# A change to a kernel

A Trainium2 kernel in Tile. Each change is traced through the code before it is run; then its result is given, and at the end why.

## The inputs

From the reference program:

~~~python
kernel_name = 'mk_metaformer_d4_conv_nhwc128_228c95'
~~~

The reference program's inputs, by name, type and shape:

~~~text
x: float32 [4, 64, 128, 128]
L0_conv_k_spec: float32 [1, 8, 16, 9, 2]
L0_conv_k_sw: float32 [1, 8]
L0_conv_k_sb: float32 [8]
L0_conv_q_spec: float32 [1, 8, 16, 9, 2]
L0_conv_q_sw: float32 [1, 8]
L0_conv_q_sb: float32 [8]
L0_conv_v_spec: float32 [1, 8, 16, 9, 2]
L0_conv_v_sw: float32 [1, 8]
L0_conv_v_sb: float32 [8]
L0_conv_p_spec: float32 [8, 1, 32, 17, 2]
L0_conv_p_sw: float32 [8, 1]
L0_conv_p_sb: float32 [1]
L0_conv_m1_spec: float32 [1, 1, 32, 17, 2]
L0_conv_m1_sw: float32 [1, 1]
L0_conv_m1_sb: float32 [1]
L0_conv_m2_spec: float32 [1, 1, 32, 17, 2]
L0_conv_m2_sw: float32 [1, 1]
L0_conv_m2_sb: float32 [1]
L0_conv_n1_g: float32 [1]
L0_conv_n1_b: float32 [1]
L0_conv_an_g: float32 [1]
L0_conv_an_b: float32 [1]
L0_conv_n2_g: float32 [1]
L0_conv_n2_b: float32 [1]
L0_conv_mo_g: float32 [1]
L0_conv_mo_b: float32 [1]
L0_ffn_W: float32 [128, 128]
L0_ffn_V: float32 [128, 128]
L0_ffn_gamma: float32 [128]
L0_ffn_beta: float32 [128]
L1_conv_enc_w: float32 [256, 128]
L1_conv_enc_b: float32 [256]
L1_conv_dec_w: float32 [128, 256]
L1_conv_dec_b: float32 [128]
L1_ffn_router_w: float32 [128, 8]
L1_ffn_router_b: float32 [8]
L1_ffn_expert_w: float32 [8, 128, 128]
L1_ffn_expert_b: float32 [8, 128]
L2_conv_ln_g: float32 [64]
L2_conv_ln_b: float32 [64]
L2_conv_in_proj_w: float32 [256, 64]
L2_conv_conv_w: float32 [128, 1, 4]
L2_conv_conv_b: float32 [128]
L2_conv_x_proj_w: float32 [36, 128]
L2_conv_dt_proj_w: float32 [128, 4]
L2_conv_dt_proj_b: float32 [128]
L2_conv_A_log: float32 [128, 16]
L2_conv_D: float32 [128]
L2_conv_out_proj_w: float32 [64, 128]
L2_conv_fc1_w: float32 [512, 128]
L2_conv_fc1_b: float32 [512]
L2_conv_fc2_w: float32 [128, 512]
L2_conv_fc2_b: float32 [128]
L2_ffn_W: float32 [128, 128]
L2_ffn_V: float32 [128, 128]
L2_ffn_gamma: float32 [128]
L2_ffn_beta: float32 [128]
L3_conv_gcn_weight: float32 [1024, 1024]
L3_conv_gcn_bias: float32 [1024]
L3_conv_gcn_q_w: float32 [256, 1024]
L3_conv_gcn_q_b: float32 [256]
L3_conv_gcn_k_w: float32 [256, 1024]
L3_conv_gcn_k_b: float32 [256]
L3_conv_gcn_v_w: float32 [1024, 1024]
L3_conv_gcn_v_b: float32 [1024]
L3_conv_q_w: float32 [256, 1024]
L3_conv_q_b: float32 [256]
L3_conv_k_w: float32 [256, 1024]
L3_conv_k_b: float32 [256]
L3_conv_v_w: float32 [1024, 1024]
L3_conv_v_b: float32 [1024]
L3_ffn_gate_w: float32 [64, 128]
L3_ffn_gate_b: float32 [64]
L3_ffn_weight1: float32 [64, 129, 512]
L3_ffn_weight2: float32 [64, 513, 128]
~~~

## The kernel

This version passes the check below. Parts that the changes do not touch are left out, as marked.

~~~python
import math
from contextlib import ExitStack
import numpy as np
import concourse.bass as bass
import concourse.tile as tile
from concourse import mybir
from concourse.masks import make_identity
F32 = mybir.dt.float32
I32 = mybir.dt.int32
# ... lines 10 to 15 stand in the diff
PSUM = bass.MemoryType.PSUM
DRAM = bass.MemoryType.DRAM
P = 128
B, H, W, C = 4, 64, 128, 128
NI = B * H
class Env:
    def __init__(self, ctx, tc):
        self.tc, self.nc = tc, tc.nc
        nc = self.nc
        pool = ctx.enter_context(tc.tile_pool(name="env", bufs=1))
        self.cells = pool
        self.scratch = ctx.enter_context(tc.tile_pool(name="scratch", bufs=4))
        self.ident = pool.tile([P, P], F32, name="ident")
        make_identity(nc, self.ident)
        self.mean_w = pool.tile([P, P], F32, name="mean_w")
        nc.vector.memset(self.mean_w, 1.0 / P)
        self.eps5 = pool.tile([P, 1], F32, name="eps5")
        nc.vector.memset(self.eps5, 1e-5)
        self.eps6 = pool.tile([P, 1], F32, name="eps6")
        nc.vector.memset(self.eps6, 1e-6)
def rsqrt(env, out, var, eps):
    nc = env.nc
    p, n = out.shape
    v = env.scratch.tile([P, 32], F32, name="rsqrt_v")[0:p, 0:n]
    t = env.scratch.tile([P, 32], F32, name="rsqrt_t")[0:p, 0:n]
    nc.vector.tensor_scalar(v, var, eps[0:p], None, ALU.add)
    nc.scalar.activation(out, v, AF.Sqrt)
    nc.vector.reciprocal(out, out)
# ... lines 44 to 47 left out
def row_stats(env, pool, x, n, tag):
    nc = env.nc
    st = pool.tile([P, n, 6], F32, name=tag + "_st")
    mv = pool.tile([P, n, 2], F32, name=tag + "_mv")
    for j in range(n):
        nc.vector.bn_stats(st[:, j, :], x[:, j, :])
        nc.vector.bn_aggr(mv[:, j, :], st[:, j, :])
    return mv
def layer_norm(env, pool, y, x, n, eps, tag):
    nc = env.nc
    mv = row_stats(env, pool, x, n, tag)
    rs = pool.tile([P, n], F32, name=tag + "_rs")
    rsqrt(env, rs, mv[:, :, 1], eps)
    for j in range(n):
        nc.vector.tensor_scalar(
            y[:, j, :], x[:, j, :], mv[:, j, 0:1], rs[:, j : j + 1], ALU.subtract, ALU.mult
        )
    return mv, rs
def image_stats(env, pool, psum, mv, n, tag):
    nc = env.nc
    mu = pool.tile([P, n], F32, name=tag + "_mu")
    var = pool.tile([P, n], F32, name=tag + "_var")
    d = pool.tile([P, n], F32, name=tag + "_d")
    ps = psum.tile([P, n], F32, name="stat")
    nc.tensor.matmul(ps, env.mean_w, mv[:, :, 0], start=True, stop=True)
    nc.vector.tensor_copy(mu, ps)
    nc.vector.tensor_sub(d, mv[:, :, 0], mu)
    nc.vector.tensor_mul(d, d, d)
    nc.vector.tensor_add(d, d, mv[:, :, 1])
    ps2 = psum.tile([P, n], F32, name="stat")
    nc.tensor.matmul(ps2, env.mean_w, d, start=True, stop=True)
    nc.vector.tensor_copy(var, ps2)
    return mu, var
def l0_constants():
# ... lines 82 to 85 left out
    th = 2 * np.pi * np.outer(n, kx) / 128
    fx = np.concatenate([np.cos(th), -np.sin(th)], 1) / 128
    k64 = np.arange(-32, 32)
    e = np.einsum("hk,wk->wh", np.exp(2j * np.pi * np.outer(np.arange(64), k64) / 64),
# ... lines 90 to 125 left out
def inverse_dft(nc, sb, psum, l1, l2, n, ex, ey, use):
    for t0 in range(0, n, 4):
        pz = psum.tile([34, 4, W], F32, name="pz")
# ... lines 129 to 133 left out
        pi = psum.tile([P, 4, C], F32, name="pi")
# ... lines 135 to 137 left out
def l0_conv(env, x, out, tscr, prm, cst):
    nc, tc = env.nc, env.tc
    KCH = ((0, 11), (11, 22), (22, 32))
    with ExitStack() as ctx:
        cp = ctx.enter_context(tc.tile_pool(name="l0cst", bufs=1))
# ... lines 143 to 166 left out
        low = [cp.tile([32, P, 34], F32, name="l1_%d" % g) for g in range(2)]
        mix = [cp.tile([P, P], F32, name="at2_%d" % g) for g in range(2)]
        with tc.tile_pool(name="l0modes", bufs=1) as mp:
# ... lines 170 to 181 left out
            with tc.tile_pool(name="l0w", bufs=1) as wp:
# ... lines 183 to 210 left out
                t0 = wp.tile([P, 1], F32, name="t0")
                nc.vector.tensor_copy(dc, sc["p_sb"])
                for h in range(8):
# ... lines 214 to 218 left out
                    pr, pi = p[:, :, :, 0], p[:, :, :, 1]
# ... lines 220 to 237 left out
            for g in range(2):
                i0 = g * P
                with ExitStack() as gctx:
# ... lines 241 to 245 left out
                    with tc.tile_pool(name="l0a", bufs=1) as ap, tc.tile_pool(name="l0b", bufs=2) as bp, tc.tile_pool(
# ... lines 247 to 252 left out
                            xt = bp.tile([P, NB, C], F32, name="xt")
# ... lines 254 to 271 left out
                                p1 = psum.tile([P, 192], F32, name="p1")
# ... lines 273 to 276 left out
                                p2 = psum.tile([64, 8, 64], F32, name="p2")
# ... lines 278 to 292 left out
                    with tc.tile_pool(name="l0a", bufs=1) as ap, tc.tile_pool(name="l0b", bufs=2) as bp, tc.tile_pool(
# ... lines 294 to 318 left out
                                pt = psum.tile([96, 3, P], F32, name="p1")
# ... lines 320 to 324 left out
                            psc = psum.tile([P, P], F32, name="p2")
# ... lines 326 to 350 left out
                            pt = psum.tile([P, P], F32, name="p1")
# ... lines 352 to 374 left out
                            pt = psum.tile([32, 4, P], F32, name="p1")
# ... lines 376 to 378 left out
                        pt = psum.tile([P, P], F32, name="p1")
# ... lines 380 to 382 left out
                        pt = psum.tile([P, P], F32, name="p1")
                        nc.tensor.transpose(pt, ah, env.ident)
                        nc.vector.scalar_tensor_tensor(at2, pt, acol, env.ident, ALU.mult, ALU.add)
        for g in range(2):
            i0 = g * P
            with tc.tile_pool(name="l0y", bufs=1) as yp:
                y = yp.tile([P, P, C], F32, name="y")
                with tc.tile_pool(name="l0t", bufs=1) as tp, tc.tile_pool(name="l0tp", bufs=3, space=PSUM) as psum:
# ... lines 391 to 394 left out
                        pm = psum.tile([P, 4, P], F32, name="pm")
# ... lines 396 to 400 left out
def l0_mixer(env, x, out, i0, y, l1, fx, fy, ex, ey, mw, sc):
    nc, tc = env.nc, env.tc
    NB = 16
    with tc.tile_pool(name="l0m", bufs=2) as sb, tc.tile_pool(name="l0s", bufs=2) as sm, tc.tile_pool(
# ... lines 405 to 409 left out
                p1 = psum.tile([P, 8, 64], F32, name="p1", bufs=1)
# ... lines 411 to 415 left out
                p2 = psum.tile([32, 8, 34], F32, name="p2", bufs=1)
# ... lines 417 to 449 left out
            xt = sb.tile([P, NB, C], F32, name="xt")
# ... lines 451 to 506 left out
def rnn_ffn(env, x, out, w, vt, gamma, beta):
    nc, tc = env.nc, env.tc
    T = H * W
    L, NCH = RNN_L, T // RNN_L
    with tc.tile_pool(name="rc", bufs=1) as cp, tc.tile_pool(name="rw", bufs=3) as sb:
        xn = cp.tile([P, B, T], F32, name="xn")
# ... lines 513 to 517 left out
        bt = cp.tile([P, 1], F32, name="bt")
# ... lines 519 to 521 left out
        st = cp.tile([P, NI // 4, 6], F32, name="st")
        bias = cp.tile([P, 1], F32, name="bias")
        start = cp.tile([P, B, NCH], F32, name="start")
        nc.vector.memset(start, 0.0)
        steps = xn.rearrange("p b (k l) -> p b k l", l=L)
        def inputs(psum, stats):
            for i in range(0, NI, 4):
                xt = sb.tile([P, 4, C], F32, name="xt")
                nc.sync.dma_start(xt, x[i : i + 4].rearrange("t w c -> w t c"))
                ln = sb.tile([P, 4, C], F32, name="ln")
# ... lines 532 to 542 left out
        def step(zp, t, prev, put):
            for b in range(0, B, 2):
                z = zp.tile([P, 2, NCH], F32, name="z")
                nc.tensor.matmul(z, wt, steps[:, b : b + 2, :, t], start=True, stop=prev is None)
                if prev is not None:
                    nc.tensor.matmul(z, vt_sb, prev(b), start=False, stop=True)
                put(z, b)
# ... lines 550 to 557 left out
        with tc.tile_pool(name="rp", bufs=2, space=PSUM) as psum:
# ... lines 559 to 562 left out
            mv = cp.tile([P, 2], F32, name="mv")
# ... lines 564 to 574 left out
        with tc.tile_pool(name="rz", bufs=4, space=PSUM) as zp:
# ... lines 576 to 578 left out
                def put(z, b):
                    if t < L - 1:
                        sigmoid(new[:, b : b + 2, :], z)
                    else:
                        sigmoid(start[:, b : b + 2, 1:NCH], z[:, :, 0 : NCH - 1])
# ... lines 584 to 605 left out
        xv = x.rearrange("(b h) w c -> h w b c", b=B)
        ov = out.rearrange("(b h) w c -> h w b c", b=B)
        with tc.tile_pool(name="rt", bufs=3, space=PSUM) as tp:
            for h in range(H):
                xt = sb.tile([P, B, C], F32, name="xt")
# ... lines 611 to 641 left out
def l1_sort(env, dscr, pk):
    nc, tc = env.nc, env.tc
    n = W * W
    with tc.tile_pool(name="sk", bufs=1) as kp, tc.tile_pool(name="st", bufs=3) as sb:
        for g in range(2):
            key = kp.tile([P, n], F32, name="key")
# ... lines 648 to 692 left out
NSORT = 8192
ROW0 = [n * (2 * W - 1 - n) // 2 for n in range(W)]
SEG, TIES = 256, 64
# ... lines 696 to 718 left out
def l1_ranks(env, dscr, pk, masks, tables):
# ... lines 720 to 723 left out
    with ExitStack() as ctx:
        kp = ctx.enter_context(tc.tile_pool(name="sk", bufs=1))
        mp = ctx.enter_context(tc.tile_pool(name="sm", bufs=3))
        sb = ctx.enter_context(tc.tile_pool(name="sb", bufs=2))
        psum = ctx.enter_context(tc.tile_pool(name="sp", bufs=1, space=PSUM))
# ... lines 729 to 742 left out
        first = kp.tile([P, 2], F32, name="first")
# ... lines 744 to 805 left out
            at = sb.tile([P, NSORT // SEG, 8], U32, name="at")
# ... lines 807 to 821 left out
            cp = sb.tile([P, NSORT // SEG, 8], I32, name="cp")
# ... lines 823 to 894 left out
        tiles = [[keys[0], keys[1]], [keys[2], keys[1]]]
# ... lines 896 to 908 left out
        pm = psum.tile([1, P], F32, name="pm")
# ... lines 910 to 921 left out
    yt = sb.tile([P, n, P], F32, name=tag + "T")
# ... lines 923 to 928 left out
def l1_distances(env, x, dscr):
    nc, tc = env.nc, env.tc
    with tc.tile_pool(name="dc", bufs=1) as cp, tc.tile_pool(name="ds", bufs=3) as sb, tc.tile_pool(
        name="dp", bufs=2, space=PSUM
    ) as psum:
# ... lines 934 to 936 left out
        for i in range(0, NI, 4):
            xt = sb.tile([P, 4, C], F32, name="xt")
            nc.sync.dma_start(xt, x[i : i + 4].rearrange("t w c -> w t c"))
            _, xT = normed_transposed(env, sb, psum, xt, 4, env.eps6, "xl")
# ... lines 941 to 947 left out
            pr = psum.tile([P, 4, P], F32, name="pr")
# ... lines 949 to 954 left out
def l1_layer(env, x, out, dscr, pk, masks, cv, ff, tables):
# ... lines 956 to 958 left out
    NB, E = 8, 8
    with tc.tile_pool(name="ec", bufs=1) as cp, tc.tile_pool(name="es", bufs=2) as sb, tc.tile_pool(
        name="ep", bufs=1, space=PSUM
    ) as psum, tc.tile_pool(name="ep2", bufs=2, space=PSUM) as ps2:
# ... lines 963 to 970 left out
        pm = psum.tile([P, C], F32, name="pl")
# ... lines 972 to 977 left out
        pm = psum.tile([P, C], F32, name="pl")
# ... lines 979 to 996 left out
        for i in range(0, NI, NB):
            xt = sb.tile([P, NB, C], F32, name="xt")
# ... lines 999 to 1001 left out
            half = rt.rearrange("p t m -> p (t m)").bitcast(I16).rearrange("p (t m s) -> p t m s", t=NB, s=2)
            above = sb.tile([P, NB, W], F32, name="above")
# ... lines 1004 to 1006 left out
            _, xT = normed_transposed(env, sb, ps2, xt, NB, env.eps6, "xl")
            nc.vector.tensor_add(xt, xt, cst.unsqueeze(1).to_broadcast([P, NB, C]))
            for j0 in range(0, NB, 4):
                pt = ps2.tile([P, 4, P], F32, name="pt")
                for j in range(4):
                    nc.tensor.matmul(pt[:, j, :], env.ident, below_t[:, j0 + j, :], start=True, stop=False)
                    nc.tensor.matmul(pt[:, j, :], above[:, j0 + j, :], env.ident, start=False, stop=True)
                wT = sb.tile([P, 4, P], F32, name="wT")
                nc.scalar.activation(wT, pt, AF.Ln, scale=1.0 / (W * W))
# ... lines 1016 to 1019 left out
                nc.vector.reciprocal(ws, pw)
# ... lines 1021 to 1024 left out
                nc.scalar.copy(v, pv)
                po = ps2.tile([P, 4, C], F32, name="pv")
                for j in range(4):
                    nc.tensor.matmul(po[:, j, :], wT[:, j, :], v[:, j, :], start=True, stop=True)
                for j in range(4):
                    xj = xt[:, j0 + j, :]
                    nc.vector.scalar_tensor_tensor(xj, po[:, j, :], ws[:, j : j + 1], xj, ALU.mult, ALU.add)
            _, xT = normed_transposed(env, sb, ps2, xt, NB, env.eps5, "xl")
# ... lines 1033 to 1036 left out
            nc.vector.tensor_add(e, pl, rb.unsqueeze(1).to_broadcast([P, NB, E]))
            mx = sb.tile([P, NB], F32, name="mx")
            nc.vector.tensor_reduce(mx, e, AX.X, ALU.max)
            nc.vector.tensor_sub(e, e, mx.unsqueeze(2).to_broadcast([P, NB, E]))
            nc.scalar.activation(e, e, AF.Exp)
            sm = sb.tile([P, NB], F32, name="sm")
            nc.vector.tensor_reduce(sm, e, AX.X, ALU.add)
            nc.vector.reciprocal(sm, sm)
            nc.vector.tensor_mul(e, e, sm.unsqueeze(2).to_broadcast([P, NB, E]))
            ei = e.unsqueeze(3).to_broadcast([P, NB, E, E])
            ej = e.unsqueeze(2).to_broadcast([P, NB, E, E])
# ... lines 1048 to 1051 left out
            nc.vector.tensor_mul(eq, eq, below.unsqueeze(1).to_broadcast([P, NB, E, E]))
# ... lines 1053 to 1056 left out
            nc.vector.scalar_tensor_tensor(g, rk, 1.5, e, ALU.is_lt, ALU.mult)
            nc.vector.tensor_reduce(sm, g, AX.X, ALU.add)
            nc.vector.reciprocal(sm, sm)
            nc.vector.tensor_mul(g, g, sm.unsqueeze(2).to_broadcast([P, NB, E]))
            for j0 in range(0, NB, 4):
                pg = psum.tile([E, 4, P], F32, name="pl")
                for j in range(4):
                    nc.tensor.transpose(pg[:, j, :], g[:, j0 + j, :], env.ident)
                gT = sb.tile([E, 4, P], F32, name="gT")
                nc.scalar.copy(gT, pg)
                pb = psum.tile([P, 4, C], F32, name="pb")
                for j in range(4):
                    nc.tensor.matmul(pb[:, j, :], gT[:, j, :], eb8, start=True, stop=True)
                nc.vector.tensor_add(xt[:, j0 : j0 + 4, :], xt[:, j0 : j0 + 4, :], pb)
                for j in range(j0, j0 + 4):
                    xj = xt[:, j, :]
                    for k in range(0, E, 4):
                        pe = ps2.tile([P, 4, C], F32, name="pv")
                        nc.tensor.matmul(pe, xT[:, j, :], ew[:, k : k + 4, :], start=True, stop=True)
                        for q in range(4):
                            nc.vector.scalar_tensor_tensor(
                                xj, pe[:, q, :], g[:, j, k + q : k + q + 1], xj, ALU.mult, ALU.add
                            )
            nc.gpsimd.dma_start(out[i : i + NB].rearrange("t w c -> w t c"), xt)
# ... lines 1081 to 1093 stand in the diff
            nc.sync.dma_start(t, src)
            return t
        half = cp.tile([P, P], F32, name="half")
        nc.vector.memset(half, 0.0)
        for b in range(2):
            nc.vector.memset(half[b * H : b * H + H, b * H : b * H + H], 1.0 / H)
        win = cp.tile([P, 2 * D], F32, name="win")
        lg = cp.tile([P, 1], F32, name="lg")
        lb = cp.tile([P, 1], F32, name="lb")
        for b in range(2):
            s = slice(b * H, b * H + H)
# ... lines 1105 to 1121 stand in the diff
        nc.scalar.activation(am, am, AF.Exp)
        nc.vector.tensor_scalar(am, am, -1.0, None, ALU.mult)
        dd = load("dd", [P, 1], prm["D"].unsqueeze(1))
        wo = load("wo", [P, H], prm["out_proj_wT"])
        f1 = load("f1", [P, F, P], prm["fc1_wT"].rearrange("c (k f) -> c k f", k=F))
# ... lines 1127 to 1248 stand in the diff
    nc.vector.tensor_reduce(m, e, AX.X, ALU.max)
    nc.vector.tensor_scalar(e, e, m, None, ALU.subtract)
    nc.scalar.activation(e, e, AF.Exp)
    nc.vector.tensor_reduce(m, e, AX.X, ALU.add)
    nc.vector.reciprocal(m, m)
    nc.vector.tensor_scalar(e, e, m, None, ALU.mult)
def l3_conv(env, x, out, prm):
    nc, tc = env.nc, env.tc
    PIX, G, KT, O = 1024, 32, 8, 2
    TOP = 2 * G // 3
    with ExitStack() as ctx:
        cp = ctx.enter_context(tc.tile_pool(name="gc", bufs=1))
        xl = [cp.tile([P, W, C], F32, name="xl%d" % g) for g in range(2)]
        gb = [cp.tile([P, P], F32, name="gb%d" % g) for g in range(2)]
        with ExitStack() as mctx:
            mp = mctx.enter_context(tc.tile_pool(name="gm", bufs=1))
            sb = mctx.enter_context(tc.tile_pool(name="gs", bufs=2))
            psum = mctx.enter_context(tc.tile_pool(name="gp", bufs=2, space=PSUM))
            poolT = mp.tile([P, KT, 2 * P], F32, name="poolT")
            for g in range(2):
                pooled = mp.tile([P, PIX], F32, name="pooled")
                for w0 in range(0, W, 4):
                    xw = xl[g][:, w0 : w0 + 4, :]
                    nc.sync.dma_start(xw, x[g * P : g * P + P, w0 : w0 + 4, :])
                    layer_norm(env, sb, xw, xw, 4, env.eps6, "ln")
                    nc.vector.tensor_reduce(
                        pooled[:, w0 * 8 : w0 * 8 + 32], xw.rearrange("p a (q b) -> p q a b", b=4), AX.XY, ALU.add
                    )
                nc.vector.tensor_scalar(pooled, pooled, 1.0 / 16, None, ALU.mult)
                for k in range(0, KT, 4):
                    pt = psum.tile([P, 4, P], F32, name="pa")
                    for j in range(4):
                        nc.tensor.transpose(pt[:, j, :], pooled[:, (k + j) * P : (k + j + 1) * P], env.ident)
                    nc.scalar.copy(poolT[:, k : k + 4, g * P : g * P + P], pt)
            preT = mp.tile([P, KT, P], F32, name="preT")
# ... lines 1284 to 1286 left out
            def column(name, n):
                t = mp.tile([P, n], F32, name=name)
                nc.sync.dma_start(t, prm[name].rearrange("(k p) -> p k", p=P))
                return t
            def weights(name, o0):
                wt = sb.tile([P, KT, O * P], F32, name="w256")
                nc.sync.dma_start(wt, prm[name].rearrange("(k p) o -> p k o", p=P)[:, :, o0 : o0 + O * P])
                return wt
            def project(name, src, n):
                wt = weights(name + "_wT", 0)
                bias = column(name + "_b", O)
                dst = mp.tile([P, O, n], F32, name=name)
                for o in range(O):
                    ps = psum.tile([P, n], F32, name="pa")
                    for k in range(KT):
                        nc.tensor.matmul(
                            ps, wt[:, k, o * P : o * P + P], src[:, k, :], start=(k == 0), stop=(k == KT - 1)
                        )
                    nc.scalar.activation(dst[:, o, :], ps, AF.Identity, bias=bias[:, o : o + 1])
                return dst
            row = mp.tile([P, PIX], F32, name="row")
            q = project("gcn_q", preT, P)
            k_ = project("gcn_k", preT, P)
            pa = psum.tile([P, P], F32, name="pa")
            for o in range(O):
                nc.tensor.matmul(pa, k_[:, o, :], q[:, o, :], start=(o == 0), stop=(o == O - 1))
            adj = mp.tile([P, G], F32, name="adj")
            for b in range(B):
                s = slice(b * G, b * G + G)
                nc.vector.tensor_copy(adj[s], pa[s, s])
            softmax_rows(env, mp, adj, G, "adj_m")
            below = mp.tile([P, PIX], F32, name="pooled").rearrange("p (i j) -> p i j", i=G)
# ... lines 1319 to 1321 left out
            ai = adj.unsqueeze(2).to_broadcast([P, G, G])
# ... lines 1323 to 1344 left out
            pa = psum.tile([P, P], F32, name="pa")
# ... lines 1346 to 1348 left out
            bias = column("gcn_v_b", KT)
            vT = mp.tile([P, KT, P], F32, name="vT")
            for p in range(KT):
                if p % O == 0:
                    wt = weights("gcn_v_wT", p * P)
                ps = psum.tile([P, P], F32, name="pa")
# ... lines 1355 to 1359 left out
            def wide(src, wname):
                for h in range(0, PIX, O * P):
                    wt = weights(wname, h)
                    ps = psum.tile([P, O * P], F32, name="pw")
# ... lines 1364 to 1369 left out
            bias = column("gcn_bias", KT)
            posT = mp.tile([P, KT, P], F32, name="vT")
            for k in range(KT):
                ps = psum.tile([P, P], F32, name="pa")
# ... lines 1374 to 1376 left out
            key = project("k", poolT, 2 * P)
# ... lines 1378 to 1383 left out
            for g in range(2):
                pa = psum.tile([P, P], F32, name="pa")
# ... lines 1386 to 1398 left out
                pa = psum.tile([P, P], F32, name="pa")
# ... lines 1400 to 1402 left out
                for h in range(2):
                    ps = psum.tile([P, 512], F32, name="pw")
# ... lines 1405 to 1410 left out
                pa = psum.tile([P, P], F32, name="pa")
# ... lines 1412 to 1415 left out
        with tc.tile_pool(name="go", bufs=3) as sb, tc.tile_pool(name="gop", bufs=4, space=PSUM) as psum:
            for g in range(2):
                for w0 in range(0, W, 8):
                    xt = sb.tile([P, 8, C], F32, name="xt")
                    nc.sync.dma_start(xt, x[g * P : g * P + P, w0 : w0 + 8, :])
                    for w in range(0, 8, 4):
                        ps = psum.tile([P, 4, C], F32, name="ps")
# ... lines 1423 to 1425 left out
def l3_ffn(env, x, out, prm):
    nc, tc = env.nc, env.tc
    E, K, T, KH = 64, 8, H * W, 4
    rows = x.rearrange("t w c -> (t w) c")
    with ExitStack() as ctx:
        cp = ctx.enter_context(tc.tile_pool(name="xc", bufs=1))
        sb = ctx.enter_context(tc.tile_pool(name="xs", bufs=2))
# ... lines 1433 to 1438 left out
        b1 = cp.tile([P, E, KH], F32, name="b1")
        b2 = cp.tile([P, C], F32, name="b2")
        for b in range(2):
            nc.sync.dma_start(b2[b * E : b * E + E], prm["weight2"][:, KH * P, :])
        with tc.tile_pool(name="xp", bufs=2, space=PSUM) as psum, tc.tile_pool(name="xq", bufs=1) as qp:
# ... lines 1444 to 1446 left out
                pt = psum.tile([P, E], F32, name="ps")
                nc.tensor.transpose(pt, b1r[:, k, :], env.ident[0:E, 0:E])
                nc.vector.tensor_copy(b1[:, :, k], pt)
            for g in range(2):
                lg = prob[g]
                for b in range(2):
                    for h in range(0, H, 4):
                        i = (2 * g + b) * H + h
                        xt = sb.tile([P, 4, C], F32, name="xt")
                        nc.sync.dma_start(xt, x[i : i + 4].rearrange("t w c -> w t c"))
                        _, xT = normed_transposed(env, sb, psum, xt, 4, env.eps5, "xl")
                        ps = psum.tile([E, 4 * P], F32, name="ps")
# ... lines 1459 to 1473 left out
                rest = qp.tile([P, T], F32, name="rest")
                nc.vector.match_replace(rest, top, lg, -1.0)
                nc.vector.scalar_tensor_tensor(lg, rest, 0.0, lg, ALU.is_lt, ALU.mult)
                at = sb.tile([P, K], I32, name="at")
# ... lines 1478 to 1481 left out
                xg = sb.tile([P, K, C], F32, name="xg")
# ... lines 1483 to 1492 left out
                pt = psum.tile([P, P], F32, name="ps")
# ... lines 1494 to 1496 left out
        NE = 4
        with tc.tile_pool(name="xw", bufs=3) as wp, tc.tile_pool(name="xwp", bufs=2, space=PSUM) as psum:
            for e0 in range(0, E, NE):
                w1 = wp.tile([P, NE, KH * P], F32, name="w1")
# ... lines 1501 to 1517 left out
                po = psum.tile([P, NE, B], F32, name="po")
# ... lines 1519 to 1524 left out
        with tc.tile_pool(name="xo", bufs=3) as op, tc.tile_pool(name="xop", bufs=3, space=PSUM) as psum:
# ... lines 1526 to 1537 left out
                            ps = psum.tile([P, 4, C], F32, name="ps")
# ... lines 1539 to 1545 left out
def metaformer(tc, a, out, cst):
    with ExitStack() as ctx:
        env = Env(ctx, tc)
        nc = tc.nc
        dp = ctx.enter_context(tc.tile_pool(name="dram", bufs=1, space=DRAM))
        state = [dp.tile([NI, W, C], F32, name="state%d" % i) for i in range(6)]
# ... lines 1552 to 1563 left out
        f0, f2 = part("L0_ffn_"), part("L2_ffn_")
# ... lines 1565 to 1596 left out
~~~

## The check

Each version is built for the chip and then run in the instruction-level simulator with its race detector on. The run must end, and the outputs must be finite and agree with the reference within bounds. A version can fail by a data race, a semaphore race, a deadlock, NaN or inf, wrong values, a read of memory that it has not written, or a refusal by the build. The simulator fills memory that was never written with NaN and refuses most reads of bytes that still belong to an earlier tile. Tile gives a tile its slot at its first write; tiles of one tag take their slots in the order in which the code first writes them, while other ready work may be reordered; a deadlock over slots is found when the kernel is built.

## Change 1, to the kernel above

~~~diff
--- before.py
+++ after.py
@@ -10,6 +10,7 @@
 U32 = mybir.dt.uint32
 I16 = mybir.dt.int16
 U8 = mybir.dt.uint8
+BF16 = mybir.dt.bfloat16
 AF = mybir.ActivationFunctionType
 ALU = mybir.AluOpType
 AX = mybir.AxisListType
@@ -1081,13 +1082,16 @@
 def l2_conv(env, x, out, prm):
     nc, tc = env.nc, env.tc
     D, S, R, F = 128, 16, 4, 4
-    NW = 4
+    NW, N = 4, 2 * S
     L = NW * C
+    HG = 4
+    LAG = 4
+    T = 2 * S
     with ExitStack() as ctx:
         cp = ctx.enter_context(tc.tile_pool(name="mc", bufs=1))
         sb = ctx.enter_context(tc.tile_pool(name="ms", bufs=2))
-        psum = ctx.enter_context(tc.tile_pool(name="mp", bufs=2, space=PSUM))
-        pbc = ctx.enter_context(tc.tile_pool(name="mb", bufs=3, space=PSUM))
+        pa = ctx.enter_context(tc.tile_pool(name="mp", bufs=2, space=PSUM))
+        pB = ctx.enter_context(tc.tile_pool(name="mb", bufs=2, space=PSUM))
         p1 = ctx.enter_context(tc.tile_pool(name="m1", bufs=1, space=PSUM))
         def load(name, shape, src):
             t = cp.tile(shape, F32, name=name)
@@ -1105,17 +1109,35 @@
             nc.sync.dma_start(win[s], prm["in_proj_wT"])
             nc.sync.dma_start(lg[s], prm["ln_g"].unsqueeze(1))
             nc.sync.dma_start(lb[s], prm["ln_b"].unsqueeze(1))
-        pb = psum.tile([P, 2], F32, name="pa")
+        pb = pa.tile([P, 2], F32, name="pa")
         for k in range(2):
             nc.tensor.matmul(pb[:, k : k + 1], win[0:H, k * D : k * D + D], lb[0:H], start=True, stop=True)
         bin_ = cp.tile([P, 2], F32, name="bin")
         nc.vector.tensor_copy(bin_, pb)
-        nc.vector.tensor_scalar(win, win, lg, None, ALU.mult)
+        nc.vector.tensor_scalar(win, win, lg, -1.0, ALU.mult, ALU.mult)
         cw = load("cw", [P, 4], prm["conv_w"].rearrange("d o k -> d (o k)"))
         cb = load("cb", [P, 1], prm["conv_b"].unsqueeze(1))
-        xp = load("xp", [P, R + 2 * S], prm["x_proj_wT"])
-        xr = cp.tile([P, 2 * S, P], F32, name="xr")
-        nc.vector.tensor_copy(xr, xp[:, R:].unsqueeze(2).to_broadcast([P, 2 * S, P]))
+        cwb = cp.tile([P, 4, P], F32, name="cwb")
+        nc.vector.tensor_copy(cwb, cw.unsqueeze(2).to_broadcast([P, 4, P]))
+        wconv = cp.tile([P, 4, D], F32, name="wconv")
+        for k in range(4):
+            pc = pa.tile([P, D], F32, name="pa")
+            nc.tensor.matmul(pc, cwb[:, k, :], env.ident, start=True, stop=True)
+            nc.vector.tensor_mul(wconv[:, k, :], win[:, 0:D], pc)
+        csum = cp.tile([P, 4], F32, name="csum")
+        nc.vector.tensor_copy(csum[:, 0:1], cw[:, 0:1])
+        for k in range(1, 4):
+            nc.vector.tensor_add(csum[:, k : k + 1], csum[:, k - 1 : k], cw[:, k : k + 1])
+        nc.vector.tensor_scalar(csum, csum, bin_[:, 0:1], None, ALU.mult)
+        nc.vector.tensor_add(cb, cb, csum[:, 3:4])
+        xp = cp.tile([P, 3 * N + R], F32, name="xp")
+        for k in range(3):
+            nc.sync.dma_start(xp[:, k * N : k * N + N], prm["x_proj_wT"][:, R:])
+        nc.sync.dma_start(xp[:, 3 * N :], prm["x_proj_wT"][:, 0:R])
+        pick = cp.tile([3 * N, N, P], BF16, name="pick")
+        for k in range(3):
+            q = slice(k * N, k * N + N)
+            nc.vector.tensor_copy(pick[q], env.ident[q, q].unsqueeze(2).to_broadcast([N, N, P]))
         dtw = load("dtw", [R, D], prm["dt_proj_wT"])
         dtb = load("dtb", [P, 1], prm["dt_proj_b"].unsqueeze(1))
         am = load("am", [P, S], prm["A_log"])
@@ -1127,122 +1149,294 @@
         b1 = load("b1", [P, F], prm["fc1_b"].rearrange("(k f) -> f k", k=F))
         f2 = load("f2", [P, F, C], prm["fc2_wT"].rearrange("(k f) c -> f k c", k=F))
         b2 = load("b2", [P, C], prm["fc2_b"].partition_broadcast(P))
+        minus1 = cp.tile([P, 1], F32, name="minus1")
+        nc.vector.memset(minus1, -1.0)
         state = [cp.tile([P, S], F32, name="state%d" % b) for b in range(2)]
-        for g in range(2):
+        chunks = [(g, w0) for g in range(2) for w0 in range(0, W, NW)]
+        boxes = [{} for _ in chunks]
+        turns = {}
+        def at(turn, *steps):
+            turns.setdefault(turn, []).extend(steps)
+        def base_table():
+            nc.scalar.preload_act_table_set("natural_log_exp_and_others")
+        def tile_of(box, key, shape, name=None, bufs=2, dt=F32, pool=None):
+            box[key] = (pool or sb).tile(shape, dt, name=name or key, bufs=bufs)
+            return box[key]
+        def norm(n, t0):
+            g, w0 = chunks[n]
+            x_ = boxes[n]
             xg = x[g * P : g * P + P]
-            last = [None, None]
-            for w0 in range(0, W, NW):
-                xt = sb.tile([P, NW, C], F32, name="xt")
-                nc.sync.dma_start(xt, xg[:, w0 : w0 + NW, :])
-                xc = sb.tile([P, NW, C], F32, name="xc")
-                layer_norm(env, sb, xc, xt, NW, env.eps6, "ln")
-                xn = xc.rearrange("p w c -> p (w c)")
-                pm = psum.tile([P, L], F32, name="pa")
-                nc.tensor.matmul(pm, half, xn, start=True, stop=True)
-                nc.vector.tensor_sub(xn, xn, pm)
-                sq = sb.tile([P, L], F32, name="sq")
-                nc.scalar.activation(sq, xn, AF.Square)
-                pm = psum.tile([P, L], F32, name="pa")
-                nc.tensor.matmul(pm, half, sq, start=True, stop=True)
-                v = sb.tile([P, L], F32, name="v")
-                nc.vector.tensor_scalar(v, pm, env.eps5, None, ALU.add)
-                nc.scalar.activation(sq, v, AF.Sqrt)
-                nc.vector.reciprocal(sq, sq)
-                t = sb.tile([P, L], F32, name="t")
-                nc.vector.tensor_mul(t, sq, sq)
-                nc.vector.tensor_mul(t, t, v)
-                nc.vector.tensor_scalar(t, t, -0.5, 1.5, ALU.mult, ALU.add)
-                nc.vector.tensor_mul(xn, xn, sq)
-                nc.vector.tensor_mul(xn, xn, t)
+            def start():
+                nc.sync.dma_start(tile_of(x_, "xt", [P, NW, C]), xg[:, w0 : w0 + NW, :])
+                tile_of(x_, "st", [P, NW, 6])
+                tile_of(x_, "mv", [P, NW, 2])
+            def stats(js):
+                for j in js:
+                    nc.vector.bn_stats(x_["st"][:, j, :], x_["xt"][:, j, :])
+                    nc.vector.bn_aggr(x_["mv"][:, j, :], x_["st"][:, j, :])
+            def var():
+                nc.vector.tensor_scalar(tile_of(x_, "v4", [P, NW]), x_["mv"][:, :, 1], env.eps6, None, ALU.add)
+            def root():
+                rs = tile_of(x_, "rs4", [P, NW])
+                nc.scalar.activation(rs, x_["v4"], AF.Ln)
+                nc.scalar.activation(rs, rs, AF.Exp, scale=-0.5)
+            def scale(js):
+                rs = x_["rs4"]
+                if 0 in js:
+                    t4, v4 = tile_of(x_, "t4", [P, NW]), x_["v4"]
+                    nc.vector.scalar_tensor_tensor(t4, rs, -0.5, rs, ALU.mult, ALU.mult)
+                    nc.vector.tensor_mul(t4, t4, v4)
+                    nc.vector.scalar_tensor_tensor(rs, t4, 1.5, rs, ALU.add, ALU.mult)
+                    tile_of(x_, "xn", [P, 3 + L], bufs=3)
+                for j in js:
+                    nc.vector.tensor_scalar(
+                        x_["xn"][:, 3 + j * C : 3 + j * C + C], x_["xt"][:, j, :], x_["mv"][:, j, 0:1],
+                        rs[:, j : j + 1], ALU.subtract, ALU.mult,
+                    )
+            def mean():
+                nc.tensor.matmul(tile_of(x_, "pm", [P, L], "pn", 1, pool=p1), half, x_["xn"][:, 3:], start=True, stop=True)
+            def centre():
+                nc.vector.tensor_sub(x_["xn"][:, 3:], x_["xn"][:, 3:], x_["pm"])
+            def square():
+                nc.scalar.activation(tile_of(x_, "sq", [P, L], bufs=1), x_["xn"][:, 3:], AF.Square)
+            def mean2():
+                nc.tensor.matmul(tile_of(x_, "pm", [P, L], "pn", 1, pool=p1), half, x_["sq"], start=True, stop=True)
+            def log():
+                nc.scalar.activation(tile_of(x_, "v", [P, L], bufs=1), x_["pm"], AF.Identity, bias=env.eps5)
+                nc.scalar.activation(tile_of(x_, "rs", [P, L], bufs=1), x_["v"], AF.Ln)
+            def exp():
+                nc.scalar.activation(x_["rs"], x_["rs"], AF.Exp, scale=-0.5)
+                nc.scalar.activation(tile_of(x_, "r2", [P, L], bufs=1), x_["rs"], AF.Square, scale=math.sqrt(0.5))
+            def newton1():
+                nc.gpsimd.tensor_tensor(x_["r2"], x_["r2"], x_["v"], ALU.mult)
+            def newton2():
+                nc.vector.scalar_tensor_tensor(x_["rs"], x_["r2"], -1.5, x_["rs"], ALU.add, ALU.mult)
+            def done():
+                xn = x_["xn"]
+                if w0 == 0:
+                    nc.gpsimd.memset(xn[:, 0:3], 0.0)
+                else:
+                    nc.gpsimd.tensor_copy(xn[:, 0:3], boxes[n - 1]["xn"][:, L : L + 3])
+                nc.gpsimd.tensor_tensor(xn[:, 3:], xn[:, 3:], x_["rs"], ALU.mult)
+            at(t0, start)
+            at(t0 + 14, lambda: stats((0, 1)))
+            at(t0 + 15, lambda: stats((2, 3)), var)
+            at(t0 + 17, root)
+            at(t0 + 18, lambda: scale((0, 1)))
+            at(t0 + 19, lambda: scale((2, 3)))
+            at(t0 + 20, mean)
+            at(t0 + 21, centre)
+            at(t0 + 22, square)
+            at(t0 + 23, mean2)
+            at(t0 + 24, log)
+            at(t0 + 25, exp)
+            at(t0 + 26, newton1)
+            at(t0 + 28, newton2)
+            at(t0 + 29, done)
+        def project(n, t0):
+            g, w0 = chunks[n]
+            x_ = boxes[n]
+            def load_res():
+                xg = x[g * P : g * P + P]
+                for b in range(2):
+                    res = tile_of(x_, "res%d" % b, [P, NW // 2, C], bufs=3)
+                    xv = xg[b * H : b * H + H].rearrange("h (q s) c -> s h q c", s=2)
+                    for s in range(2):
+                        nc.sync.dma_start(res[s * H : s * H + H], xv[s, :, w0 // 2 : w0 // 2 + NW // 2, :])
+            def conv(b):
+                hs = slice(b * H, b * H + H)
+                pc = tile_of(x_, "pc%d" % b, [P, L], "pa", pool=pa)
+                for k in range(4):
+                    nc.tensor.matmul(pc, wconv[hs, k, :], x_["xn"][hs, k : k + L], start=(k == 0), stop=(k == 3))
+                if w0 == 0:
+                    for t in range(3):
+                        nc.vector.tensor_sub(pc[:, t : t + 1], pc[:, t : t + 1], csum[:, 2 - t : 3 - t])
+            def silu():
+                for b in range(2):
+                    nc.scalar.activation(tile_of(x_, "xs%d" % b, [P, L]), x_["pc%d" % b], AF.Silu, bias=cb)
                 for b in range(2):
                     hs = slice(b * H, b * H + H)
-                    xv = xg[hs].rearrange("h (q s) c -> s h q c", s=2)
-                    ov = out[g * P + b * H : g * P + b * H + H].rearrange("h (q s) c -> s h q c", s=2)
-                    qs = slice(w0 // 2, w0 // 2 + NW // 2)
-                    res = sb.tile([P, NW // 2, C], F32, name="res")
-                    for s in range(2):
-                        nc.sync.dma_start(res[s * H : s * H + H], xv[s, :, qs, :])
-                    xi = sb.tile([P, 3 + L], F32, name="xi%d" % b)
-                    if w0 == 0:
-                        nc.vector.memset(xi[:, 0:3], 0.0)
-                    else:
-                        nc.vector.tensor_copy(xi[:, 0:3], last[b][:, L : L + 3])
-                    last[b] = xi
-                    pi = psum.tile([P, L], F32, name="pa")
-                    nc.tensor.matmul(pi, win[hs, 0:D], xn[hs], start=True, stop=True)
-                    nc.scalar.activation(xi[:, 3:], pi, AF.Identity, bias=bin_[:, 0:1])
-                    pz = psum.tile([P, L], F32, name="pa")
-                    nc.tensor.matmul(pz, win[hs, D:], xn[hs], start=True, stop=True)
-                    z = sb.tile([P, L], F32, name="z")
-                    nc.scalar.activation(z, pz, AF.Silu, bias=bin_[:, 1:2])
-                    xs = sb.tile([P, L], F32, name="xs")
-                    nc.vector.tensor_scalar(xs, xi[:, 0:L], cw[:, 0:1], None, ALU.mult)
-                    for k in range(1, 4):
-                        nc.vector.scalar_tensor_tensor(xs, xi[:, k : k + L], cw[:, k : k + 1], xs, ALU.mult, ALU.add)
-                    nc.scalar.activation(xs, xs, AF.Silu, bias=cb)
-                    pr = psum.tile([R, L], F32, name="pa")
-                    nc.tensor.matmul(pr, xp[:, 0:R], xs, start=True, stop=True)
-                    r = sb.tile([R, L], F32, name="r")
-                    nc.scalar.copy(r, pr)
-                    pu = psum.tile([P, L], F32, name="pa")
-                    nc.tensor.matmul(pu, dtw, r, start=True, stop=True)
-                    u = sb.tile([P, L], F32, name="u")
-                    nc.scalar.activation(u, pu, AF.Identity, bias=dtb)
-                    e = sb.tile([P, L], F32, name="e")
-                    nc.scalar.activation(e, u, AF.Abs)
-                    nc.scalar.activation(e, e, AF.Exp, scale=-1.0)
-                    w = sb.tile([P, L], F32, name="w")
-                    nc.vector.tensor_scalar(w, e, 1.0, None, ALU.add)
-                    lw = sb.tile([P, L], F32, name="lw")
-                    nc.scalar.activation(lw, w, AF.Ln)
-                    nc.vector.tensor_scalar(w, w, -1.0, 1e-30, ALU.add, ALU.add)
-                    nc.vector.reciprocal(w, w)
-                    nc.vector.scalar_tensor_tensor(lw, lw, 1e-30, w, ALU.add, ALU.mult)
-                    nc.vector.tensor_mul(lw, lw, e)
-                    dt = sb.tile([P, L], F32, name="dt")
-                    nc.vector.scalar_tensor_tensor(dt, u, 0.0, lw, ALU.max, ALU.add)
-                    dx = sb.tile([P, L], F32, name="dx")
-                    nc.vector.tensor_mul(dx, dt, xs)
-                    hist = sb.tile([P, S, L], F32, name="hist")
-                    py = p1.tile([P, L], F32, name="py")
-                    for s in range(S):
-                        da = sb.tile([P, L], F32, name="da", bufs=3)
-                        nc.scalar.activation(da, dt, AF.Exp, scale=am[:, s : s + 1])
-                        pB = pbc.tile([P, L], F32, name="pbc")
-                        nc.tensor.matmul(pB, xr[:, s, :], xs, start=True, stop=True)
-                        db = sb.tile([P, L], F32, name="db", bufs=3)
-                        nc.vector.tensor_mul(db, dx, pB)
-                        first = 0.0 if w0 == 0 else state[b][:, s : s + 1]
-                        nc.vector.tensor_tensor_scan(hist[:, s, :], da, db, first, ALU.mult, ALU.add)
-                        pC = pbc.tile([P, L], F32, name="pbc")
-                        nc.tensor.matmul(pC, xr[:, S + s, :], xs, start=True, stop=True)
-                        nc.vector.tensor_mul(db, hist[:, s, :], pC)
-                        nc.tensor.matmul(py, env.ident, db, start=(s == 0), stop=(s == S - 1))
-                    nc.vector.tensor_copy(state[b], hist[:, :, L - 1])
-                    y = sb.tile([P, L], F32, name="y")
-                    nc.vector.scalar_tensor_tensor(y, xs, dd, py, ALU.mult, ALU.add)
-                    nc.vector.tensor_mul(y, y, z)
-                    po = psum.tile([P, NW, H], F32, name="pa")
-                    for j in range(NW):
-                        nc.tensor.matmul(po[:, j, :], y[:, j * C : j * C + C], wo, start=True, stop=True)
-                    o = sb.tile([P, NW * H], F32, name="o")
-                    nc.scalar.copy(o, po.rearrange("c w h -> c (w h)"))
-                    pf = p1.tile([P, F, NW * H], F32, name="pf")
+                    pz = tile_of(x_, "pz%d" % b, [P, L], "pa", pool=pa)
+                    nc.tensor.matmul(pz, win[hs, D:], x_["xn"][hs, 3:], start=True, stop=True)
+                for b in range(2):
+                    nc.scalar.activation(
+                        tile_of(x_, "z%d" % b, [P, L]), x_["pz%d" % b], AF.Silu, bias=bin_[:, 1:2]
+                    )
+                base_table()
+            def bcr(b):
+                ps = tile_of(x_, "ps%d" % b, [3 * N + R, L], "pa", pool=pa)
+                nc.tensor.matmul(ps, xp, x_["xs%d" % b], start=True, stop=True)
+                nc.scalar.copy(tile_of(x_, "bt%d" % b, [3 * N, L], dt=BF16), ps[0 : 3 * N])
+                nc.scalar.copy(tile_of(x_, "r%d" % b, [R, L], bufs=1), ps[3 * N :])
+            def rest(b):
+                nc.vector.tensor_sub(
+                    tile_of(x_, "rest%d" % b, [2 * N, L], bufs=1), x_["ps%d" % b][0 : 2 * N], x_["bt%d" % b][0 : 2 * N]
+                )
+            def middle(b):
+                nc.scalar.copy(x_["bt%d" % b][0 : 2 * N], x_["rest%d" % b])
+            def low(b):
+                bt = x_["bt%d" % b]
+                nc.gpsimd.tensor_tensor(bt[0:N], x_["rest%d" % b][0:N], bt[0:N], ALU.subtract)
+            def steps(b):
+                pu = tile_of(x_, "pu%d" % b, [P, L], "pa", pool=pa)
+                nc.tensor.matmul(pu, dtw, x_["r%d" % b], start=True, stop=True)
+            def parts(b):
+                pu = x_["pu%d" % b]
+                nc.scalar.activation(tile_of(x_, "e%d" % b, [P, L], bufs=1), pu, AF.Abs, bias=dtb)
+                nc.scalar.activation(tile_of(x_, "up%d" % b, [P, L], bufs=1), pu, AF.Relu, bias=dtb)
+            def exp(b):
+                nc.scalar.activation(x_["e%d" % b], x_["e%d" % b], AF.Exp, scale=-1.0)
+            def one_more(b):
+                w = tile_of(x_, "w%d" % b, [P, L], bufs=1)
+                nc.scalar.activation(w, x_["e%d" % b], AF.Identity, bias=1.0)
+                nc.scalar.activation(tile_of(x_, "w1%d" % b, [P, L], "w1", 1), w, AF.Identity, bias=minus1)
+            def log(b):
+                nc.scalar.activation(x_["w%d" % b], x_["w%d" % b], AF.Ln)
+            def lost(b):
+                nc.gpsimd.tensor_tensor(x_["e%d" % b], x_["e%d" % b], x_["w1%d" % b], ALU.subtract)
+            def add_lost(b):
+                nc.gpsimd.tensor_tensor(x_["up%d" % b], x_["up%d" % b], x_["e%d" % b], ALU.add)
+            def size(b):
+                nc.gpsimd.tensor_tensor(
+                    tile_of(x_, "dt%d" % b, [P, L]), x_["w%d" % b], x_["up%d" % b], ALU.add
+                )
+            def scaled(b):
+                nc.gpsimd.tensor_tensor(
+                    tile_of(x_, "dx%d" % b, [P, L]), x_["dt%d" % b], x_["xs%d" % b], ALU.mult
+                )
+            at(t0, lambda: conv(0))
+            at(t0 + 1, lambda: conv(1))
+            at(t0 + 2, silu)
+            at(t0 + 4, lambda: bcr(0))
+            at(t0 + 5, lambda: bcr(1), lambda: rest(0))
+            at(t0 + 6, lambda: middle(0), lambda: rest(1))
+            at(t0 + 7, lambda: middle(1))
+            at(t0 + 9, lambda: low(0))
+            at(t0 + 10, lambda: low(1))
+            at(t0 + 11, lambda: steps(0))
+            at(t0 + 12, lambda: parts(0), lambda: steps(1))
+            at(t0 + 13, lambda: exp(0), lambda: parts(1))
+            at(t0 + 14, lambda: one_more(0), lambda: exp(1))
+            at(t0 + 15, lambda: lost(0))
+            at(t0 + 16, lambda: one_more(1), lambda: log(0))
+            at(t0 + 17, lambda: lost(1), lambda: log(1))
+            at(t0 + 18, lambda: add_lost(0))
+            at(t0 + 19, lambda: size(0))
+            at(t0 + 20, lambda: add_lost(1), load_res)
+            at(t0 + 21, lambda: size(1))
+            at(t0 + 22, lambda: scaled(0))
+            at(t0 + 24, lambda: scaled(1))
+        def leave(n, t0):
+            g, w0 = chunks[n]
+            x_ = boxes[n]
+            def sums(b):
+                y = tile_of(x_, "y%d" % b, [P, L], bufs=1)
+                nc.vector.scalar_tensor_tensor(y, x_["xs%d" % b], dd, x_["py%d" % b], ALU.mult, ALU.add)
+            def gate(b):
+                nc.gpsimd.tensor_tensor(x_["y%d" % b], x_["y%d" % b], x_["z%d" % b], ALU.mult)
+            def project_out(b):
+                po = p1.tile([P, NW, H], F32, name="pn")
+                for j in range(NW):
+                    nc.tensor.matmul(po[:, j, :], x_["y%d" % b][:, j * C : j * C + C], wo, start=True, stop=True)
+                nc.scalar.copy(tile_of(x_, "o%d" % b, [P, NW * H], bufs=1), po.rearrange("c w h -> c (w h)"))
+            def bias(b):
+                res = x_["res%d" % b]
+                nc.gpsimd.tensor_tensor(res, res, b2.unsqueeze(1).to_broadcast([P, NW // 2, C]), ALU.add)
+            def layer1(b):
+                for k0 in range(0, F, 2):
+                    pf = tile_of(x_, "pf%d%d" % (b, k0), [P, 2, NW * H], "pa", pool=pa)
+                    for k in range(2):
+                        nc.tensor.matmul(pf[:, k, :], f1[:, k0 + k, :], x_["o%d" % b], start=True, stop=True)
+            def gelu(b):
+                gl = tile_of(x_, "gl%d" % b, [P, F, NW * H], bufs=1)
+                for k in range(F):
+                    nc.scalar.activation(
+                        gl[:, k, :], x_["pf%d%d" % (b, k // 2 * 2)][:, k % 2, :], AF.Gelu, bias=b1[:, k : k + 1]
+                    )
+            def layer2(b):
+                p2 = tile_of(x_, "p2%d" % b, [P, NW // 2, C], "pn", 1, pool=p1)
+                for q in range(NW // 2):
                     for k in range(F):
-                        nc.tensor.matmul(pf[:, k, :], f1[:, k, :], o, start=True, stop=True)
-                    gl = sb.tile([P, F, NW * H], F32, name="gl")
-                    for k in range(F):
-                        nc.scalar.activation(gl[:, k, :], pf[:, k, :], AF.Gelu, bias=b1[:, k : k + 1])
-                    p2 = psum.tile([P, NW // 2, C], F32, name="pa")
-                    for q in range(NW // 2):
-                        for k in range(F):
-                            nc.tensor.matmul(
-                                p2[:, q, :], gl[:, k, q * P : q * P + P], f2[:, k, :], start=(k == 0), stop=(k == F - 1)
-                            )
-                    nc.vector.tensor_add(res, res, b2.unsqueeze(1).to_broadcast([P, NW // 2, C]))
-                    nc.vector.tensor_add(res, res, p2)
-                    for s in range(2):
-                        nc.gpsimd.dma_start(ov[s, :, qs, :], res[s * H : s * H + H])
+                        nc.tensor.matmul(
+                            p2[:, q, :], x_["gl%d" % b][:, k, q * P : q * P + P], f2[:, k, :],
+                            start=(k == 0), stop=(k == F - 1),
+                        )
+            def put(b):
+                res = x_["res%d" % b]
+                nc.vector.tensor_add(res, res, x_["p2%d" % b])
+                ov = out[g * P + b * H : g * P + b * H + H].rearrange("h (q s) c -> s h q c", s=2)
+                for s in range(2):
+                    nc.sync.dma_start(ov[s, :, w0 // 2 : w0 // 2 + NW // 2, :], res[s * H : s * H + H])
+            at(t0 - S + LAG, lambda: sums(0))
+            at(t0 - S + LAG + 3, lambda: gate(0))
+            at(t0 + LAG, lambda: sums(1))
+            at(t0 + LAG + 1, lambda: gate(1))
+            at(t0 + 6, lambda: project_out(0))
+            at(t0 + 7, lambda: project_out(1), lambda: bias(0))
+            at(t0 + 8, lambda: layer1(0), lambda: bias(1))
+            at(t0 + 9, lambda: gelu(0), lambda: layer1(1), lambda: gelu(1), base_table)
+            at(t0 + 11, lambda: layer2(0))
+            at(t0 + 12, lambda: put(0), lambda: layer2(1))
+            at(t0 + 13, lambda: put(1))
+        def unit(t):
+            n, b, s = t // T, t % T // S, t % S
+            return boxes[n], b, s, chunks[n][1] == 0
+        units = len(chunks) * T
+        live = {}
+        def decay(t):
+            x_, b, s, _ = unit(t)
+            da = sb.tile([P, L], F32, name="da", bufs=5)
+            nc.scalar.activation(da, x_["dt%d" % b], AF.Exp, scale=am[:, s : s + 1])
+            live["da", t] = da
+        def spread(t):
+            x_, b, s, _ = unit(t)
+            bs = pB.tile([P, L], F32, name="bs")
+            nc.tensor.matmul(bs, pick[:, s, :], x_["bt%d" % b], start=True, stop=True)
+            cs = p1.tile([P, L], F32, name="cs")
+            nc.tensor.matmul(cs, pick[:, S + s, :], x_["bt%d" % b], start=True, stop=True)
+            cc = sb.tile([P, L], F32, name="cc", bufs=4)
+            nc.scalar.copy(cc, cs)
+            live["bs", t], live["cc", t] = bs, cc
+        def one_state(t):
+            x_, b, s, first = unit(t)
+            db = p1.tile([P, L], F32, name="db")
+            nc.vector.tensor_mul(db, x_["dx%d" % b], live.pop(("bs", t)))
+            if s % HG == 0:
+                live["hist"] = sb.tile([P, HG, L], F32, name="hist", bufs=3)
+            hist = live["hist"]
+            h = hist[:, s % HG, :]
+            nc.vector.tensor_tensor_scan(
+                h, live.pop(("da", t)), db, 0.0 if first else state[b][:, s : s + 1], ALU.mult, ALU.add
+            )
+            gs = sb.tile([P, L], F32, name="gs", bufs=6)
+            nc.gpsimd.tensor_tensor(gs, h, live.pop(("cc", t)), ALU.mult)
+            if s % HG == HG - 1:
+                nc.gpsimd.tensor_copy(state[b][:, s - HG + 1 : s + 1], hist[:, :, L - 1])
+            live["gs", t] = gs
+        def summed(t):
+            x_, b, s, _ = unit(t)
+            if s == 0:
+                tile_of(x_, "py%d" % b, [P, L], "py", 1, pool=p1)
+            nc.tensor.matmul(x_["py%d" % b], env.ident, live.pop(("gs", t)), start=(s == 0), stop=(s == S - 1))
+        nc.scalar.activation(minus1, minus1, AF.Copy)
+        E_ = mybir.EngineType
+        with tc.manual_schedule(engines={E_.PE, E_.Activation, E_.DVE, E_.Pool}):
+            base_table()
+            for n in range(len(chunks)):
+                norm(n, T * (n - 2))
+                project(n, T * (n - 1))
+                leave(n, T * (n + 1))
+            for t in range(-2 * T, units + T):
+                if 0 <= t + 3 < units:
+                    decay(t + 3)
+                if 0 <= t + 1 < units:
+                    spread(t + 1)
+                if 0 <= t < units:
+                    one_state(t)
+                for step in turns.pop(t, ()):
+                    step()
+                if 0 <= t - LAG < units:
+                    summed(t - LAG)
 def softmax_rows(env, sb, e, n, name):
     nc = env.nc
     m = sb.tile([P, 1], F32, name=name)
~~~

### Trace

1. Hunks in order.
- Hunk 1 adds `BF16`.
- Hunk 2 adds `N = 32`, `HG = 4`, `LAG = 4`, `T = 32`. The PSUM pools become `pa` (bufs 2), `pB` (bufs 2), `p1` (bufs 1).
- Hunk 3 negates `win` and adds `cwb`, `wconv`, `csum`, a folded `cb`, `xp` [128, 100] and bf16 `pick` [96, 32, 128].
- Hunk 4 replaces the loop by `norm`, `project`, `leave` and per-state units in `tc.manual_schedule`. PSUM tags: `pa`, `bs`, `pn`, `cs`, `db`, `py`.

2. Do the banks fit? `pa` 2, `bs` 2, and `pn`, `cs`, `db`, `py` 1 each give 8 of 8. The largest tile is 512 fp32, one bank; `pf` is 2×256. SBUF per partition, in KiB: `xt` 4, `xn` 3×2060 B, about 6, four `norm` tiles 8, `res` 6, `xs`, `z`, `dt`, `dx` 8 each, `bt` 4, `r`, `rest`, `e`, `up`, `w`, `y` 4 each, `w1` 2, `o` 2, `gl` 8, `da` 10, `cc` 8, `hist` 24, `gs` 12, about 150. `mc` adds about 20. The total is far below 208.

3. Are the operands legal? The Trainium skill, "PSUM — Partial Sum Buffer", bars GpSimd from PSUM and allows a VectorE instruction one PSUM tensor input, with 4-byte writes. GpSimd operands are `r2`, `v`, `xn`, `rs`, `bt`, `rest`, `e`, `w1`, `up`, `w`, `dt`, `dx`, `xs`, `y`, `z`, `res`, `b2`, `gs`, `hist`, `cc`, `state`: all SBUF. `tensor_mul(db, dx, bs)` has one PSUM input and an fp32 PSUM output. The scan reads only `db` from PSUM. `pick[q]` starts at 0, 32, 64, and `ps[96:]` starts on a quadrant boundary. In `conv` both operands share `hs`; in `spread` both are bf16 on 96 partitions.

4. Does the sign come out? `newton1` gives r2 = 0.5·rs²·v. `newton2` gives (r2 − 1.5)·rs, the negative of the Newton result, so `xn` is negated. The `-1.0` on `win` cancels it. `bin_` is copied from `pb` before `win` is scaled, and `wconv` is formed after. `scale` gives (1.5 − 0.5·rs²·v)·rs, positive.

5. Is the folded convolution equal? `pc[m, d]` = Σ `cwb[p,k,m]`·`ident[p,d]` = cw[d,k], so `wconv[h,k,d]` = win[h,d]·cw[d,k]. `cb` gains bin·(cw0+..+cw3). At column 0 of a first chunk taps 0..2 see padding, and `csum[:, 2]` is subtracted; column 1 takes `csum[:, 1]`, column 2 `csum[:, 0]`. These VectorE writes follow `stop=(k == 3)`, so no matmul adds onto them. The halo `boxes[n - 1]["xn"][:, L : L + 3]` was finished in `done` 32 turns earlier, with bufs 3; n = 32 has `w0 == 0` and takes the memset.

6. Does the bf16 split sum back? All three blocks start as hi. `rest` = ps − hi on rows 0:64. `middle` writes mid on rows 0:64, `low` writes rest − mid on rows 0:32. `pick[:, s, :]` selects rows s, 32+s, 64+s: low + mid + hi, near fp32 accuracy. Rows 0..15 of a block are B and 16..31 are C, matching `xp[:, R:]` before.

7. Softplus: dt = relu(u) + ln(w) + (e − (w − 1)), with w = 1+e. The last term is the rounding of 1+e, at most about 6e-8, and for tiny e it yields e. `w1` is written before `log` overwrites `w`. No division remains, so no inf arises here.

8. Do `pa` slots cycle? Turn phases mod 32, leave(n−2) before project(n): pc0 at 0, pc1 at 1, pz0, pz1 at 2, ps0 at 4, ps1 at 5, pf00, pf02 at 8, pf10, pf12 at 9, pu0 at 11, pu1 at 12. Each needs the tile two back released. pz0 follows both Silu reads of pc. ps0 is last read by `rest(0)` at 5 and ps1 by `rest(1)` at 6, before 8. `gelu(0)` is issued before `layer1(1)`. pu0 and pu1 are read at 12 and 13. Every reader precedes the next writer in program order.

9. Single-slot tags. `pn`: po0 at 6 and po1 at 7 are copied at once; p20 at 11 is read by `put(0)` at 12 ahead of `layer2(1)`; p21 is read at 13; pm at 20 is read at 21, pm at 23 at 24. `w1`: `one_more(0)` 14, `lost(0)` 15, `one_more(1)` 16, `lost(1)` 17. `cs` and `db` are read within their own step.

10. `py` has one bank for two halves. For chunk n = 0, `summed(15)` runs at the end of turn 19, `sums(0)` at 32 − 16 + 4 = 20, and `summed(16)` opens py1 after the steps of turn 20. `summed(31)` is at 35, `sums(1)` at 36, then `summed(32)` starts the next py0. Reader before reallocation in both cases; each group owns its bank.

11. Two-slot tiles across chunks. xs0(n) is written at T(n−1)+2 and last read at Tn+20; xs0(n+2) comes at T(n+1)+2. xs1(n) is read by `sums(1)` at T(n+1)+4, yet xs1(n+2) is written in `silu` at T(n+1)+2, two turns earlier. With n = 0: xs1(0) and xs1(1) hold both slots, `silu` of chunk 2 stands at turn 34, `sums(1)` of chunk 0 at turn 36. z1(0) is the same, with `gate(1)` at 37.

12. Does that close into a cycle? ScalarE holds its program order under the manual schedule, and the Trainium skill, "PSUM — Partial Sum Buffer", states that the ScalarE and VectorE queues are strict FIFO and matmuls run in program order. The xs1(2) activation at turn 34 waits for `sums(1)`. `sums(1)` needs `summed(31)` at turn 35 on PE. PE holds pz0(2) and pz1(2) at turn 34 ahead of it. pz1(2) needs the slot of pc1(2), whose reader is that same xs1(2) activation. The four waits form a ring. A second ring exists on VectorE: `one_state(36)` precedes `sums(1)` and needs `da` from `decay(36)` at turn 33, which is clear, so only the PE ring counts. The Trainium skill does not say what `manual_schedule` does; the printed engine set names PE, Activation, DVE and Pool, and the ring rests on those orders being kept.

13. Remaining places. `res` has bufs 3: res(0) is written at −12 and read by 45, res(3) is loaded at 84. bt1(0) is last read at 30, bt1(2) written at 37. dt1 and dx1 are rewritten at 53 and 56, after unit 31. `hist`, `da`, `cc`, `gs` have slots beyond their lead. `state[b]` is written at s = 3, 7, 11, 15 a chunk before its read. The last step, 32·64+13, lies under `units + T`.

14. Weighing. Values, banks and operands check out. The ring of step 12 holds on every schedule that keeps program order on PE and ScalarE, first at turn 34: matmul pz1(2) waits on the `pc1` slot, its reader waits on an `xs1` slot, and that slot waits on a later matmul. Only a reordering of `summed(31)` ahead of pz1(2) would open it. The forecast is a slot deadlock found at build.

Verdict before the run: it deadlocks (chance of passing: 12 in 100).

### Result

The version deadlocked.

~~~text
DeadlockException: Deadlock detected!
Tile xt_59306 (needed by I-59307, InstDMACopy from kernel.py::1170) is waiting for a slot of tag 'xt' (without tag= or offset=, a tile's tag is its name) of pool 'ms' (bufs=2); all of that tag's slots are held by xt_58554, xt_58712.
Tile res0_60423 (needed by I-60424, InstDMACopy from kernel.py::1245) is waiting for a slot of tag 'res0' (without tag= or offset=, a tile's tag is its name) of pool 'ms' (bufs=3); all of that tag's slots are held by res0_58651, res0_59095, res0_59759.
Tile res1_60426 (needed by I-60427, InstDMACopy from kernel.py::1245) is waiting for a slot of tag 'res1' (without tag= or offset=, a tile's tag is its name) of pool 'ms' (bufs=3); all of that tag's slots are held by res1_58654, res1_59098, res1_59762.
Tile w1_58630 (needed by I-58631, InstActivation from kernel.py::1292) is waiting for a slot of tag 'w1' (without tag= or offset=, a tile's tag is its name) of pool 'ms' (bufs=1); all of that tag's slots are held by w1_58628.
If the tiles on a line above must be live at the same time, raise bufs= for their tag or give some of them another tag.
  line 1787, in kernel: with tile.TileContext(nc) as tc:
~~~

## Trying a fix

The message has w1_58630, needed by I-58631 at line 1292, waiting on tag `w1`, bufs=1, held by w1_58628. In `one_more(1)`, `tile_of(x_, "w%d" % b, ...)` takes its key as name, so `w` is also tagged `w1`. Line 1292 asks for that one slot under the explicit name `"w1"`, but reads `w`, which `log(1)` still needs later on ScalarE. The `xt`, `res0` and `res1` waits follow. The `w1` temporary needs its own tag; renaming it parts the two without changing their lifetimes. Step 11 of the trace also stands: `xs1` and `z1` of chunk n are read at turns T(n+1)+4 and +5, while chunk n+2 writes both at T(n+1)+2. Both need a third slot, so they are mended too.

~~~diff
--- before.py
+++ after.py
@@ -1254,5 +1254,5 @@
             def silu():
                 for b in range(2):
-                    nc.scalar.activation(tile_of(x_, "xs%d" % b, [P, L]), x_["pc%d" % b], AF.Silu, bias=cb)
+                    nc.scalar.activation(tile_of(x_, "xs%d" % b, [P, L], bufs=3), x_["pc%d" % b], AF.Silu, bias=cb)
                 for b in range(2):
                     hs = slice(b * H, b * H + H)
@@ -1261,5 +1261,5 @@
                 for b in range(2):
                     nc.scalar.activation(
-                        tile_of(x_, "z%d" % b, [P, L]), x_["pz%d" % b], AF.Silu, bias=bin_[:, 1:2]
+                        tile_of(x_, "z%d" % b, [P, L], bufs=3), x_["pz%d" % b], AF.Silu, bias=bin_[:, 1:2]
                     )
                 base_table()
@@ -1290,5 +1290,5 @@
                 w = tile_of(x_, "w%d" % b, [P, L], bufs=1)
                 nc.scalar.activation(w, x_["e%d" % b], AF.Identity, bias=1.0)
-                nc.scalar.activation(tile_of(x_, "w1%d" % b, [P, L], "w1", 1), w, AF.Identity, bias=minus1)
+                nc.scalar.activation(tile_of(x_, "w1%d" % b, [P, L], "wm", 1), w, AF.Identity, bias=minus1)
             def log(b):
                 nc.scalar.activation(x_["w%d" % b], x_["w%d" % b], AF.Ln)
~~~

Tag `wm` is read by `lost(0)` at turn 15 before `one_more(1)` at 16 rewrites it, and `w1` now holds only `w` of half 1. With three slots, chunk n+3 rewrites `xs1` and `z1` at T(n+2)+2, long after their last reads. The cost is 2 KiB for `wm` and 8 KiB for the two pairs, near 160 KiB in `ms`, below 208 with `mc`. The other slot orders close on a recount; a value or race fault that the deadlock hid remains possible. Chance of passing: 84 in 100.

The patched version passed the check.

The run confirms that the three hunks together pass; the patched version was not run on a chip. It cures the fault: `w` and the temporary no longer share a slot, and the computation is unchanged. It gives up only SBUF, about 10 KiB per partition. No run tested a hunk alone, so "Both need a third slot" is not proven; it follows from the turns if the engines keep program order.

## Why change 1 failed

A tile without `tag=` is tagged by its name, and `name=name or key` makes a formatted key the name. An instruction that writes one tile while reading another of the same one-slot tag waits on itself: the slot is released after its last reader. The original kernel formed w − 1 in place in `w` and wrote the logarithm to `lw`, so it had no such pair.

On a chip. The build stops while the instructions are being ordered, so no program exists and nothing reaches a chip.

The trace in hindsight. The deadlock was forecast by another cause: step 12's `xs1` ring follows from the code if the engines keep program order, but it lies later and no run tested it alone.

Step 9 is false: "`w1`: `one_more(0)` 14, `lost(0)` 15, `one_more(1)` 16" counts two tiles per chunk; the tag holds three, two of them live at 16.

Step 2 is false: it counts `w` 4 and "`w1` 2", but the three tiles have only two tags, `w0` and `w1`, which take 4 KiB together. The listed sizes add up to about 150, so the total is about 148.

Step 14 is false twice. "First at turn 34": the stop is at turn −32 + 16 = −16. "Only a reordering of `summed(31)`" would not do: `one_state(36)` precedes `sums(1)` and needs `bs` from `spread(36)`, also behind pz1(2), which step 12's "only the PE ring counts" missed.

Step 12 rested on a guess about `manual_schedule`, which the runs leave unsettled.

To carry over. Where a change builds tile names by formatting, such as `"w%d" % b`, expand each name for every index and compare it with the literal names in the same pool. Two tiles that share a one-slot tag cannot be input and output of one instruction.
